# A change to a kernel

A Trainium2 kernel in raw Bass. Each change is traced through the code before it is run; then its result is given, and at the end why.

## The kernel

This version passes the check below. Parts that the changes do not touch are left out, as marked.

~~~python
from contextlib import ExitStack, contextmanager
import concourse.bass as bass
from concourse import mybir
F32 = mybir.dt.float32
F32R = mybir.dt.float32r
I32 = mybir.dt.int32
ALU = mybir.AluOpType
ACT = mybir.ActivationFunctionType
AX = mybir.AxisListType
P = 128
D = 256
DC = D // P
TOK = 128
PAIR = 2 * TOK
# ... lines 15 to 19 left out
    def sem(name):
        made.append(nc.alloc_semaphore(name=f"{tag}_{name}"))
        return made[-1]
# ... lines 23 to 25 left out
class Own:
    def __init__(self, eng, sem):
        self.eng, self.sem, self.n = eng, sem, 0
    def link(self, ins):
        ins.then_inc(self.sem, 1)
        self.n += 1
    def wait(self):
        self.eng.wait_ge(self.sem, self.n)
    def step(self, ins):
        self.link(ins)
        self.wait()
    def clear(self):
        if self.n:
            self.wait()
# ... lines 40 to 48 left out
def rsqrt_guess(own, eng, var, v_eps, half, y):
    own.step(eng.tensor_scalar(v_eps, var, EPS, None, ALU.add))
    own.link(eng.tensor_scalar(half, v_eps, -0.5, None, ALU.mult))
    own.step(eng.tensor_scalar(y.bitcast(I32), v_eps.bitcast(I32), 1, None, ALU.logical_shift_right))
def newton(own, eng, half, y, t):
    for _ in range(3):
        own.step(eng.tensor_tensor(t, y, y, ALU.mult))
        own.step(eng.tensor_tensor(t, t, half, ALU.mult))
        own.step(eng.tensor_scalar(t, t, 1.5, None, ALU.add))
        own.step(eng.tensor_tensor(y, y, t, ALU.mult))
def cross_attention(nc, ident, gate, x_src, x_dst, ctxT, wqT, wkT, wvT, woT, bias, ln2, H, tag):
    B, _, S = ctxT.shape
    HD = wqT.shape[1]
    dh = HD // H
    C = HD // P
    HC = H // C
    G = H // 4
    S2 = S + S % 2
    SCALE = float(dh) ** -0.5
    NP = x_src.shape[0] // PAIR
    PB = NP // B
    TB = 2 * PB
    RING = 4
    MANY = H > 8
    Q_ON_DVE = C > 2
    AHEAD = 3 if ln2 else 2
    QW = C * PAIR
    xs = x_src.rearrange("(n t p) d -> n p t d", t=2, p=P)
    xd = x_dst.rearrange("(n t p) d -> n p t d", t=2, p=P)
    assert PB == RING and 4 * S <= 512 and H % 8 == 0
    with semaphores(nc, tag) as sem, ExitStack() as ctx:
        def sb(name, shape, dt=F32):
            return ctx.enter_context(nc.sbuf_tensor(f"{tag}_{name}", shape, dt))
        wq_raw = sb("wq_raw", [P, DC, HD])
        wq = [sb("wq_hi", [P, DC, HD], F32R), sb("wq_lo", [P, DC, HD], F32R)]
        wo_raw = sb("wo_raw", [P, C, D])
        wo = [sb("wo_hi", [P, C, D], F32R), sb("wo_lo", [P, C, D], F32R)]
        wk = sb("wk", [P, DC, HD])
        wv = sb("wv", [P, DC, HD])
        cx = sb("cx", [P, DC, S])
        one = sb("one", [P, 1])
        head_mask = sb("head_mask", [P, HC])
        qbias = sb("qbias", [P, C])
        kbias = sb("kbias", [P, C])
        vbias = sb("vbias", [S, HD])
        obias = sb("obias", [P, D])
        ln_sb = sb("ln_sb", [P, 2, DC])
        kt = sb("kt", [P, C, S])
        kt_part = [sb("kt_hi", [P, C, S], F32R), sb("kt_lo", [P, C, S], F32R)]
        kblk = [sb("kblk_hi", [P, C, HC, S], F32R), sb("kblk_lo", [P, C, HC, S], F32R)]
        vt = sb("vt", [S, HD])
        vpad = [sb("vpad_hi", [P, H * P + P], F32R), sb("vpad_lo", [P, H * P + P], F32R)]
        x = sb("x", [P, RING, 2, D])
        res = sb("res", [P, RING, 2, D])
        stats = sb("stats", [P, 4, 6])
        mv = sb("mv", [P, 2, 2, 2])
        rs = sb("rs", [P, 2, 4, 2])
        xn = sb("xn", [P, 2, 2, D])
        xt = sb("xt", [P, DC, PAIR])
        xt_part = [sb("xt_hi", [P, DC, PAIR], F32R), sb("xt_lo", [P, DC, PAIR], F32R)]
        qt = sb("qt", [P, C, PAIR])
        q_part = [sb("q_hi", [P, 2, C, PAIR], F32R), sb("q_lo", [P, 2, C, PAIR], F32R)]
        prob = sb("prob", [P, 2, H, S2])
        half_sum = sb("half_sum", [P, 2, H, S2 // 2])
        negmax = sb("negmax", [P, H])
        rsum = sb("rsum", [P, 2, 2, H])
        rwide = sb("rwide", [P, 2, HD])
        pt = [sb("pt_hi", [P, 2, H, PAIR], F32R), sb("pt_lo", [P, 2, H, PAIR], F32R)]
        ot = sb("ot", [P, C, PAIR])
        rt = sb("rt", [P, C, PAIR])
        o_part = [sb("o_hi", [P, C, PAIR], F32R), sb("o_lo", [P, C, PAIR], F32R)]
        ps_s = ctx.enter_context(nc.psum_tensor(f"{tag}_ps_s", [P, G, 512], F32))
        ps_t = ctx.enter_context(nc.psum_tensor(f"{tag}_ps_t", [P, 2, 512], F32))
        ps_o = ctx.enter_context(nc.psum_tensor(f"{tag}_ps_o", [P, C, PAIR], F32))
        ps_m = ctx.enter_context(nc.psum_tensor(f"{tag}_ps_m", [P, 512 * max(1, C // 2)], F32))
        def diag(v):
            step = P + dh
            return [v[0:S, c * HC * P:c * HC * P + HC * step].rearrange("s (j w) -> s j w", w=step)[:, :, 0:dh]
                    for c in range(C)]
        s_w = [sem(f"w{i}") for i in range(6)]
        s_small = sem("small")
        s_ctx = sem("ctx")
# ... lines 131 to 136 stand in the diff
        ln_done = ln2_done if ln2 else ln1
        e_xt, e_q, e_s, e_t, e_pv, e_rt, e_o, e_k, e_v = (sem(n) for n in (
            "pe_xt", "pe_q", "pe_s", "pe_t", "pe_pv", "pe_rt", "pe_o", "pe_k", "pe_v"))
        xt_raw, xt_hi, xt_lo = sem("xt_raw"), sem("s_xt_hi"), sem("s_xt_lo")
        qt_raw, q_hi, q_lo = sem("qt_raw"), sem("s_q_hi"), sem("s_q_lo")
        kt_raw, kt_hi, kt_lo, kb_hi, kb_lo = (sem(n) for n in ("s_kt", "s_kt_hi", "s_kt_lo", "s_kb_hi", "s_kb_lo"))
        vt_raw, v_hi, v_lo = sem("s_vt"), sem("s_v_hi"), sem("s_v_lo")
        d_sub, a_exp, d_r = sem("sub"), sem("exp"), sem("r")
        p_sum, r_biased = sem("p_sum"), sem("r_biased")
        t_hi, t_lo = sem("t_hi"), sem("t_lo")
        r_wide, rt_copied = sem("r_wide"), sem("rt_copied")
        o_raw, o_hi, o_lo, d_fin = sem("o_raw"), sem("s_o_hi"), sem("s_o_lo"), sem("fin")
        own_v, own_a, own_p = sem("own_v"), sem("own_a"), sem("own_p")
        def batches(eng, body, own=None):
            body(0, True)
            if own:
                own.clear()
            with eng.Fori(1, B) as b:
                body(b, False)
                if own:
                    own.clear()
        def q_low(eng, n, par):
            eng.wait_ge(q_hi, n + 1)
            eng.tensor_tensor(q_part[1][:, par, :, :], qt[:, :, :], q_part[0][:, par, :, :],
                              ALU.subtract).then_inc(q_lo, 1)
        block = ctx.enter_context(nc.Block())
        @block.sync
        def _(sp):
            def load_x(n, at):
                sp.dma_start(x[:, at % RING, :, :], xs[n]).then_inc(x_in[at % RING], 16)
            def load_ctx(b):
                sp.dma_start(cx[:, :, :], ctxT[b].rearrange("(c p) s -> p c s", p=P)).then_inc(s_ctx, 16)
            load_x(0, 0)
            load_ctx(0)
            for i, (dst, src) in enumerate(((wk, wkT), (wv, wvT), (wq_raw, wqT), (wo_raw, woT))):
                sp.dma_start(dst[:, :, :], src.rearrange("(c p) n -> p c n", p=P)).then_inc(s_w[i], 16)
            small = []
            if bias:
                bq, bk, bv, bo = bias
                small += [(qbias[:, :], bq),
                          (kbias[:, :], bk),
                          (vbias[:, :], spread(bv.rearrange("(a n) -> a n", a=1), 0, S)),
                          (obias[:, :], spread(bo.rearrange("(a n) -> a n", a=1), 0, P))]
            if ln2:
                small += [(ln_sb[:, i, :], v) for i, v in enumerate(ln2)]
            for dst, src in small:
                sp.dma_start(dst, src).then_inc(s_small, 16)
            for n in range(1, AHEAD + 1):
                load_x(n, n)
            def store(n, p):
                sp.wait_ge(d_fin, n + 1)
                sp.dma_start(xd[n], res[:, p % RING, :, :]).then_inc(x_out[p % RING], 16)
            def body(b, first, last=False):
                for p in range(PB):
                    n = PB * b + p
                    if p == 1:
                        sp.wait_ge(e_v, b + 1)
                        load_ctx(0 if last else b + 1)
                    if not first:
                        sp.wait_ge(x_out[p], 16 * b)
                    sp.dma_start(res[:, p, :, :], xs[n]).then_inc(r_in[p], 16)
                    m = p + AHEAD + 1
                    if not (first and m < RING):
                        sp.wait_ge(ln1, n + AHEAD - 2)
                    load_x(m - PB if last and m >= PB else n + AHEAD + 1, m)
                    if not (first and p < 2):
                        store(n - 2, p - 2)
            body(0, True)
            with sp.Fori(1, B - 1) as b:
                body(b, False)
            body(B - 1, False, True)
            for n in (NP - 2, NP - 1):
                store(n, n)
            for i in range(RING):
                sp.wait_ge(x_out[i], 16 * B)
                sp.wait_ge(x_in[i], 16 * len(range(i, NP + AHEAD + 1, RING)))
        @block.tensor
        def _(pe):
            def k_proj(b, t):
                pe.wait_ge(s_ctx, 16 * b + 16)
                for c in range(C):
                    for k in range(DC):
                        mm = pe.matmul(ps_m[:, c * S:(c + 1) * S], wk[:, k, c * P:(c + 1) * P], cx[:, k, :],
                                       start=k == 0, stop=k == DC - 1)
                mm.then_inc(e_k, 1)
            def v_proj():
                for k in range(DC):
                    mm = pe.matmul(ps_m[0:S, 0:HD], cx[:, k, :], wv[:, k, :], start=k == 0, stop=k == DC - 1)
# ... lines 225 to 243 left out
            def scores(n, t, T):
                par = (t // 2) % 2
                cols = slice((t % 2) * TOK, (t % 2) * TOK + TOK)
                for g in range(G):
                    per = min(HC, 4)
                    for j in range(4 // per):
                        h = 4 * g + j * per
                        c = h // HC
                        for i, (a, kk) in enumerate(split_passes(q_part, kblk)):
                            mm = pe.matmul(ps_s[:, g, j * per * S:(j + 1) * per * S], a[:, par, c, cols],
# ... lines 254 to 256 left out
            def p_transpose(T, t, half):
                pe.wait_ge(a_exp, T + 1)
                for g in range(G // 2 * half, G // 2 * (half + 1)):
# ... lines 260 to 262 left out
                    for j in range(4):
                        mm = pe.transpose(ps_t[0:S, g % 2, j * TOK:(j + 1) * TOK],
                                          prob[:, t % 2, 4 * g + j, 0:S], ident[:, :])
                    mm.then_inc(e_t, 1)
            def pv(n, par, part):
                if part == 0:
                    pe.wait_ge(t_lo, G * (2 * n + 1) + G // 2)
                elif part == 2:
                    pe.wait_ge(t_lo, G * (2 * n + 2))
                for h in range(H // 4 * part, H // 4 * (part + 1)):
                    c, j = divmod(h, HC)
                    for i, (v, a) in enumerate(split_passes(vpad, pt)):
                        mm = pe.matmul(ps_o[:, c, :], v[:, h * P:(h + 1) * P], a[:, par, h, :],
                                       start=j == 0 and i == 0, stop=j == HC - 1 and i == 2)
                if part == 3:
# ... lines 278 to 376 left out
            pe.wait_ge(d_fin, n - 1)
            r_transpose(n - 1)
            pv(n - 1, (n - 1) % 2, 3)
            pe.wait_ge(rt_copied, n)
            out_proj(n - 1)
        @block.scalar
        def _(act):
            own = Own(act, own_a)
            def x_parts(n):
                act.wait_ge(e_xt, n + 1)
                if not (isinstance(n, int) and n == 0):
                    act.wait_ge(xt_lo, n)
                for c in range(DC):
                    src = ps_m[:, c * PAIR:(c + 1) * PAIR]
                    if ln2:
                        ins = act.activation(xt[:, c, :], src, ACT.Identity, bias=ln_sb[:, 1, c:c + 1],
                                             scale=ln_sb[:, 0, c:c + 1])
                    else:
                        ins = act.activation(xt[:, c, :], src, ACT.Copy)
                ins.then_inc(xt_raw, 1)
                act.wait_ge(xt_raw, n + 1)
                if not (isinstance(n, int) and n == 0):
                    act.wait_ge(e_q, n)
                act.activation(xt_part[0][:, :, :], xt[:, :, :], ACT.Copy).then_inc(xt_hi, 1)
            def q_parts(n, par):
                act.wait_ge(e_q, n + 1)
                if not (isinstance(n, int) and n == 0):
                    act.wait_ge(q_lo, n)
                for c in range(C):
                    src = ps_m[:, c * PAIR:(c + 1) * PAIR]
                    if bias:
                        ins = act.activation(qt[:, c, :], src, ACT.Identity, bias=qbias[:, c:c + 1], scale=SCALE)
                    else:
                        ins = act.activation(qt[:, c, :], src, ACT.Copy, scale=SCALE)
                ins.then_inc(qt_raw, 1)
                act.wait_ge(qt_raw, n + 1)
                act.activation(q_part[0][:, par, :, :], qt[:, :, :], ACT.Copy).then_inc(q_hi, 1)
            def k_parts(b):
                act.wait_ge(e_k, b + 1)
                if not (isinstance(b, int) and b == 0):
                    act.wait_ge(kt_lo, b)
                    act.wait_ge(kb_hi, b)
                for c in range(C):
                    src = ps_m[:, c * S:(c + 1) * S]
                    if bias:
                        ins = act.activation(kt[:, c, :], src, ACT.Identity, bias=kbias[:, c:c + 1], scale=1.0)
                    else:
                        ins = act.activation(kt[:, c, :], src, ACT.Copy)
                ins.then_inc(kt_raw, 1)
                act.wait_ge(kt_raw, b + 1)
                act.activation(kt_part[0][:, :, :], kt[:, :, :], ACT.Copy).then_inc(kt_hi, 1)
            def v_parts(b, n):
                act.wait_ge(vt_raw, b + 1)
                if n is not None:
                    act.wait_ge(e_pv, n)
                for c, dst in enumerate(diag(vpad[0])):
                    ins = act.activation(dst, vt[:, c * P:(c + 1) * P].rearrange("s (j w) -> s j w", w=dh), ACT.Copy)
                ins.then_inc(v_hi, 1)
            def prob_hi(T, par, t, half):
                for g in range(G // 2 * half, G // 2 * (half + 1)):
                    act.wait_ge(e_t, G * T + g + 1)
                    dst = pt[0][0:S, par, 4 * g:4 * g + 4, t * TOK:(t + 1) * TOK]
                    act.activation(dst, ps_t[0:S, g % 2, :].rearrange("s (h q) -> s h q", h=4),
                                   ACT.Copy).then_inc(t_hi, 1)
            def exp(T, t):
                act.wait_ge(d_sub, T + 1)
                act.activation(prob[:, t, :, 0:S], prob[:, t, :, 0:S], ACT.Exp).then_inc(a_exp, 1)
            def rt_copy(n):
                act.wait_ge(e_rt, n + 1)
                if not (isinstance(n, int) and n == 0):
                    act.wait_ge(o_raw, n)
                act.activation(rt[:, :, :], ps_m[:, 0:QW].rearrange("p (c q) -> p c q", c=C),
                               ACT.Copy).then_inc(rt_copied, 1)
            def out_hi(n):
                act.wait_ge(o_raw, n + 1)
                if not (isinstance(n, int) and n == 0):
                    act.wait_ge(e_o, n)
                act.activation(o_part[0][:, :, :], ot[:, :, :], ACT.Copy).then_inc(o_hi, 1)
            if small_n := 16 * ((4 if bias else 0) + (2 if ln2 else 0)):
                act.wait_ge(s_small, small_n)
# ... lines 457 to 463 stand in the diff
                act.activation(hi[0][:, :, :], raw[:, :, :], ACT.Copy).then_inc(w_hi, 1)
            x_parts(0)
            q_parts(0, 0)
            def body(b, first):
                for p in range(PB):
                    n = PB * b + p
                    T = 2 * n
                    one_before, two_before = not first or p >= 1, not first or p >= 2
                    if one_before:
                        if not first or p >= 3:
                            act.wait_ge(e_pv, n - 2)
                        prob_hi(T - 1, (p - 1) % 2, 1, 0)
                    if two_before:
                        out_hi(n - 2)
                    x_parts(n + 1)
                    if one_before:
                        prob_hi(T - 1, (p - 1) % 2, 1, 1)
                    if p == PB - 1:
                        k_parts(b + 1)
                    exp(T, 0)
                    if two_before:
                        act.wait_ge(e_pv, n - 1)
                    prob_hi(T, p % 2, 0, 0)
                    if not MANY:
                        exp(T + 1, 1)
                    q_parts(n + 1, (p + 1) % 2)
                    prob_hi(T, p % 2, 0, 1)
                    if one_before:
                        rt_copy(n - 1)
                    if MANY:
                        exp(T + 1, 1)
# ... lines 495 to 500 stand in the diff
            out_hi(n - 2)
            prob_hi(2 * n - 1, (n - 1) % 2, 1, 1)
            rt_copy(n - 1)
            out_hi(n - 1)
        @block.gpsimd
        def _(pool):
            own = Own(pool, own_p)
            own.link(pool.memset(one[:, :], 1.0))
            own.step(pool.memset(head_mask[:, :], 1.0))
            own.step(pool.affine_select(out=head_mask[:, :], in_=head_mask[:, :], compare_op=ALU.is_ge, fill=0.0,
                                        base=0, pattern=[[-dh, HC]], channel_multiplier=1))
            pool.affine_select(out=head_mask[:, :], in_=head_mask[:, :], compare_op=ALU.is_ge, fill=0.0,
                               base=dh - 1, pattern=[[dh, HC]], channel_multiplier=-1).then_inc(s_const, 1)
            def root(n, par):
                pool.wait_ge(stat, n + 1)
                at = slice(0, 2) if ln2 else slice(par, par + 1)
                newton(own, pool, rs[:, at, 1, :], rs[:, at, 2, :], rs[:, at, 3, :])
                pool.sem_inc(root_done, 1)
            def x_low(n):
                pool.wait_ge(xt_hi, n + 1)
                pool.tensor_tensor(xt_part[1][:, :, :], xt[:, :, :], xt_part[0][:, :, :],
                                   ALU.subtract).then_inc(xt_lo, 1)
            def o_low(n):
                pool.wait_ge(o_hi, n + 1)
                if not (isinstance(n, int) and n == 0):
                    pool.wait_ge(e_o, n)
                pool.tensor_tensor(o_part[1][:, :, :], ot[:, :, :], o_part[0][:, :, :],
                                   ALU.subtract).then_inc(o_lo, 1)
            def widen(n, par, t):
                pool.wait_ge(d_r, 2 * n + t + 1)
                if not (isinstance(n, int) and n == 0):
                    pool.wait_ge(e_rt, n)
                pool.tensor_tensor(rwide[:, t, :].rearrange("p (h w) -> p h w", w=dh),
                                   spread(rsum[:, par, t, :].unsqueeze(2), 2, dh),
                                   one[:, :].unsqueeze(2).broadcast_to([P, H, dh]), ALU.mult).then_inc(r_wide, 1)
            def k_low(b):
                pool.wait_ge(kt_hi, b + 1)
                if not (isinstance(b, int) and b == 0):
                    pool.wait_ge(kb_lo, b)
                pool.tensor_tensor(kt_part[1][:, :, :], kt[:, :, :], kt_part[0][:, :, :],
                                   ALU.subtract).then_inc(kt_lo, 1)
            def k_block_low(b, T):
                pool.wait_ge(kt_lo, b + 1)
                if T is not None:
                    pool.wait_ge(e_s, T)
                for c in range(C):
                    ins = pool.tensor_tensor(kblk[1][:, c, :, :], spread(kt_part[1][:, c, :].unsqueeze(1), 1, HC),
                                             spread(head_mask[:, :].unsqueeze(2), 2, S), ALU.mult)
                ins.then_inc(kb_lo, 1)
            def fold(T, t):
                if MANY:
                    pool.wait_ge(a_exp, T + 1)
                    if not (isinstance(T, int) and T < 2):
                        pool.wait_ge(d_r, T - 1)
                    pool.tensor_tensor(half_sum[:, t, :, :], prob[:, t, :, 0:S2 // 2], prob[:, t, :, S2 // 2:S2],
                                       ALU.add).then_inc(p_sum, 1)
            def add_bias(n, at, times):
                if bias:
                    pool.wait_ge(r_in[at], 16 * times)
                    pool.tensor_tensor(res[:, at, :, :], res[:, at, :, :], spread(obias[:, :].unsqueeze(1), 1, 2),
                                       ALU.add).then_inc(r_biased, 1)
            def v_low(b):
                pool.wait_ge(v_hi, b + 1)
                for c, (hi, lo) in enumerate(zip(diag(vpad[0]), diag(vpad[1]))):
# ... lines 565 to 571 stand in the diff
            v_low(0)
            root(1, 1)
            x_low(0)
            if not Q_ON_DVE:
                q_low(pool, 0, 0)
            if ln2:
                root(2, 0)
            def body(b, first):
                for p in range(PB):
                    n = PB * b + p
                    T = 2 * n
                    one_before, two_before = not first or p >= 1, not first or p >= 2
                    if two_before:
                        o_low(n - 2)
                    if one_before:
                        widen(n - 1, (p - 1) % 2, 0)
                        fold(T - 1, 1)
                    x_low(n + 1)
                    if one_before:
                        widen(n - 1, (p - 1) % 2, 1)
                    root(n + AHEAD, (p + AHEAD) % 2)
                    if p == PB - 1:
                        k_low(b + 1)
                    fold(T, 0)
                    if not Q_ON_DVE:
                        q_low(pool, n + 1, (p + 1) % 2)
                    if p == PB - 1:
                        k_block_low(b + 1, 2 * n + 2)
                    if p == 0 and not first:
                        v_low(b)
                    if one_before:
                        add_bias(n - 1, (p - 1) % RING, b + (1 if p else 0))
            if bias:
                pool.wait_ge(s_small, 16 * 4)
                own.step(pool.tensor_scalar(obias[:, :], obias[:, :], gate, None, ALU.mult))
            own.clear()
            batches(pool, body, own)
            o_low(NP - 2)
            widen(NP - 1, (NP - 1) % 2, 0)
            fold(2 * NP - 1, 1)
            widen(NP - 1, (NP - 1) % 2, 1)
            add_bias(NP - 1, RING - 1, B)
            o_low(NP - 1)
        @block.vector
        def _(dve):
            own = Own(dve, own_v)
            def ln_stats(n, par, at, times, second=True):
                dve.wait_ge(x_in[at], 16 * times)
                second = second and ln2
                sources = [(x[:, at, :, :], par)]
                if second:
                    dve.wait_ge(ln1, n)
                    sources.append((xn[:, 1 - par, :, :], 1 - par))
                if not (isinstance(n, int) and n < 2):
                    dve.wait_ge(ln_done, n - 1)
                for i, (src, _) in enumerate(sources):
                    for t in range(2):
                        own.link(dve.bn_stats(stats[:, 2 * i + t, :], src[:, t, :]))
                own.wait()
                for i, (_, q) in enumerate(sources):
                    for t in range(2):
                        own.link(dve.bn_aggr(mv[:, q, t, :], stats[:, 2 * i + t, :]))
                own.wait()
                q = slice(0, 2) if second else slice(par, par + 1)
                rsqrt_guess(own, dve, mv[:, q, :, 1], rs[:, q, 0, :], rs[:, q, 1, :], rs[:, q, 2, :])
                dve.tensor_scalar(rs[:, q, 2, :].bitcast(I32), rs[:, q, 2, :].bitcast(I32), -1, RSQRT_MAGIC,
                                  ALU.mult, ALU.add).then_inc(stat, 1)
            def layer_norm(n, par, src, done):
                for t in range(2):
                    ins = dve.tensor_scalar(xn[:, par, t, :], src[:, t, :], mv[:, par, t, 0:1],
                                            rs[:, par, 2, t:t + 1], ALU.subtract, ALU.mult)
                ins.then_inc(done, 1)
            def layer_norm_1(n, par, at):
                dve.wait_ge(root_done, n + 1)
                if not (isinstance(n, int) and n < 2):
                    dve.wait_ge(e_xt, n - 1)
                layer_norm(n, par, x[:, at, :, :], ln1)
            def layer_norm_2(n, par):
                if ln2:
                    dve.wait_ge(root_done, n + 2)
                    layer_norm(n, par, xn[:, par, :, :], ln2_done)
            def v_bias(b):
                dve.wait_ge(e_v, b + 1)
                if not (isinstance(b, int) and b == 0):
                    dve.wait_ge(v_lo, b)
                if bias:
                    dve.tensor_tensor(vt[:, :], ps_m[0:S, 0:HD], vbias[:, :], ALU.add).then_inc(vt_raw, 1)
                else:
                    dve.tensor_copy(vt[:, :], ps_m[0:S, 0:HD]).then_inc(vt_raw, 1)
            def k_block(b, T):
                dve.wait_ge(kt_hi, b + 1)
                if T is not None:
                    dve.wait_ge(e_s, T)
                for c in range(C):
                    ins = dve.tensor_tensor(kblk[0][:, c, :, :], spread(kt_part[0][:, c, :].unsqueeze(1), 1, HC),
                                            spread(head_mask[:, :].unsqueeze(2), 2, S), ALU.mult)
                ins.then_inc(kb_hi, 1)
            sc = ps_s[:, :, 0:4 * S].rearrange("p g (h s) -> p g h s", h=4)
            def shift(T, t):
                dve.wait_ge(e_s, T + 1)
                own.step(dve.tensor_reduce(negmax[:, :].rearrange("p (g h) -> p g h", h=4), sc, AX.X, ALU.max,
                                           negate=True))
                if not (isinstance(T, int) and T < 2):
                    dve.wait_ge(e_t, G * (T - 1))
                dve.tensor_tensor(prob[:, t, :, 0:S].rearrange("p (g h) s -> p g h s", h=4), sc,
                                  spread(negmax[:, :].rearrange("p (g h) -> p g h", h=4).unsqueeze(3), 3, S),
                                  ALU.add).then_inc(d_sub, 1)
            def prob_lo(T, par, t, half):
                for g in range(G // 2 * half, G // 2 * (half + 1)):
                    dve.wait_ge(t_hi, G * T + g + 1)
                    cols = slice(t * TOK, (t + 1) * TOK)
                    dve.tensor_tensor(pt[1][0:S, par, 4 * g:4 * g + 4, cols],
                                      ps_t[0:S, g % 2, :].rearrange("s (h q) -> s h q", h=4),
                                      pt[0][0:S, par, 4 * g:4 * g + 4, cols], ALU.subtract).then_inc(t_lo, 1)
            def recip_sum(T, par, t):
                if MANY:
                    dve.wait_ge(p_sum, T + 1)
                else:
                    dve.wait_ge(a_exp, T + 1)
                own.step(dve.tensor_reduce(rsum[:, par, t, :], half_sum[:, t, :, :] if MANY else prob[:, t, :, 0:S],
                                           AX.X, ALU.add))
                dve.reciprocal(rsum[:, par, t, :], rsum[:, par, t, :]).then_inc(d_r, 1)
            def normalize(n):
                dve.wait_ge(e_pv, n + 1)
                dve.wait_ge(rt_copied, n + 1)
                if not (isinstance(n, int) and n == 0):
                    dve.wait_ge(o_lo, n)
                dve.tensor_tensor(ot[:, :, :], ps_o[:, :, :], rt[:, :, :], ALU.mult).then_inc(o_raw, 1)
            def residual(n, at, times):
                dve.wait_ge(e_o, n + 1)
                if bias:
                    dve.wait_ge(r_biased, n + 1)
                else:
                    dve.wait_ge(r_in[at], 16 * times)
                src = ps_m[:, 0:2 * D].rearrange("p (t d) -> p t d", t=2)
                dve.scalar_tensor_tensor(out=res[:, at, :, :], in0=src, scalar=gate, in1=res[:, at, :, :],
                                         op0=ALU.mult, op1=ALU.add).then_inc(d_fin, 1)
            own.link(dve.memset(rs[:, :, :, :], 1.0))
            own.link(dve.memset(vpad[0][:, :].bitcast(F32), 0.0))
            own.link(dve.memset(vpad[1][:, :].bitcast(F32), 0.0))
            own.wait()
# ... lines 713 to 722 stand in the diff
            if bias:
                dve.wait_ge(s_small, 16 * 4)
            v_bias(0)
            ln_stats(1, 1, 1, 1)
            layer_norm_2(0, 0)
            for i, (part, raw) in enumerate(((wq, wq_raw), (wo, wo_raw))):
                dve.wait_ge(w_hi, i + 1)
                dve.tensor_tensor(part[1][:, :, :], raw[:, :, :], part[0][:, :, :], ALU.subtract).then_inc(w_lo, 1)
            layer_norm_1(1, 1, 1)
            if Q_ON_DVE:
                q_low(dve, 0, 0)
# ... lines 734 to 739 stand in the diff
                    T = 2 * n
                    m = p + AHEAD
                    one_before, two_before = not first or p >= 1, not first or p >= 2
                    layer_norm_2(n + 1, (p + 1) % 2)
                    if two_before:
                        normalize(n - 2)
                    if one_before:
                        if not first or p >= 3:
                            dve.wait_ge(e_pv, n - 2)
                        prob_lo(T - 1, (p - 1) % 2, 1, 0)
                    shift(T, 0)
                    if one_before and MANY:
                        recip_sum(T - 1, (p - 1) % 2, 1)
                    if one_before:
                        prob_lo(T - 1, (p - 1) % 2, 1, 1)
                    if not MANY:
                        recip_sum(T, p % 2, 0)
                    ln_stats(n + AHEAD, m % 2, m % RING, b + 1 + m // RING)
                    if two_before:
                        residual(n - 2, (p - 2) % RING, b + p // 2)
                        dve.wait_ge(e_pv, n - 1)
                    prob_lo(T, p % 2, 0, 0)
                    shift(T + 1, 1)
                    if MANY:
                        recip_sum(T, p % 2, 0)
                    if p == PB - 1:
                        k_block(b + 1, 2 * n + 2)
                    if Q_ON_DVE:
                        q_low(dve, n + 1, (p + 1) % 2)
                    prob_lo(T, p % 2, 0, 1)
                    layer_norm_1(n + AHEAD, m % 2, m % RING)
                    if not MANY:
                        recip_sum(T + 1, p % 2, 1)
                    if p == 0 and not first:
                        v_bias(b)
            own.clear()
            batches(dve, body, own)
            n = NP
            normalize(n - 2)
            if MANY:
                recip_sum(2 * n - 1, (n - 1) % 2, 1)
            prob_lo(2 * n - 1, (n - 1) % 2, 1, 0)
            prob_lo(2 * n - 1, (n - 1) % 2, 1, 1)
            residual(n - 2, RING - 2, B)
            normalize(n - 1)
            residual(n - 1, RING - 1, B)
WCH = 1024
class FfnWeights:
    def __init__(self, w1T, w2T, h1T, h2T, w3T):
        self.K = {"w1": w1T.shape[0] // P, "w2": w2T.shape[0] // P, "h1": h1T.shape[0] // P,
                  "h2": h2T.shape[0] // P, "w3": w3T.shape[0] // P}
        self.src = []
        self.at = {}
        col = 0
        for name, w in (("w1", w1T), ("w2", w2T), ("h1", h1T), ("h2", h2T), ("w3", w3T)):
            self.at[name] = (col, w.shape[1])
            per = WCH // w.shape[1]
            for k in range(0, self.K[name], per):
                self.src.append(w[k * P:(k + per) * P, :].rearrange("(k p) n -> p k n", p=P))
            col += self.K[name] * w.shape[1]
        self.cols = col
        assert col == WCH * len(self.src)
    def chunk(self, w, name, k, a, b):
        at, width = self.at[name]
        return w[:, at + k * width + a:at + k * width + b]
def feed_forward(nc, ident, gate, x_src, x_dst, fw, w, scales, s3, exact, tag):
    BT = 4
    BLK = BT * TOK
    NB = x_src.shape[0] // BLK
    HC = fw.K["h1"]
    XR = 2
    xs = x_src.rearrange("(n t p) d -> n p t d", t=BT, p=P)
    xd = x_dst.rearrange("(n t p) d -> n p t d", t=BT, p=P)
    ADT = F32R if exact else F32
    PARTS = 2 if exact else 1
    U = 2 * HC
    with semaphores(nc, tag) as sem, ExitStack() as ctx:
        def sb(name, shape, dt=F32):
            return ctx.enter_context(nc.sbuf_tensor(f"{tag}_{name}", shape, dt))
        x = sb("x", [P, XR, BT, D])
# ... lines 820 to 838 left out
        e_y, d_y, rooted = sem("pe_y"), sem("y_done"), sem("root")
# ... lines 840 to 842 left out
        def blocks(eng, body, own=None, end=NB // XR):
# ... lines 844 to 972 left out
        def _(pool):
            own = Own(pool, own_p)
            def root(b):
                pool.wait_ge(stat, b + 1)
                newton(own, pool, rs[:, 1, :], rs[:, 2, :], rs[:, 3, :])
                pool.sem_inc(rooted, 1)
# ... lines 979 to 983 left out
            root(0)
            x_low(0)
            def body(b, u, i, first):
                root(b + 1)
# ... lines 988 to 991 left out
        def _(dve):
            own = Own(dve, own_v)
            def ln_stats(b, at, times):
                dve.wait_ge(x_in[at], 16 * times)
                if not (isinstance(b, int) and b == 0):
                    dve.wait_ge(ln, b)
                for t in range(BT):
                    own.link(dve.bn_stats(stats[:, t, :], x[:, at, t, :]))
                own.wait()
                for t in range(BT):
                    own.link(dve.bn_aggr(mv[:, t, :], stats[:, t, :]))
                own.wait()
                rsqrt_guess(own, dve, mv[:, :, 1], rs[:, 0, :], rs[:, 1, :], rs[:, 2, :])
                dve.tensor_scalar(rs[:, 2, :].bitcast(I32), rs[:, 2, :].bitcast(I32), -1, RSQRT_MAGIC,
                                  ALU.mult, ALU.add).then_inc(stat, 1)
# ... lines 1007 to 1019 left out
            ln_stats(0, 0, 1)
            layer_norm(0, 0)
            def body(b, u_, i, first):
# ... lines 1023 to 1033 left out
                for u in range(U):
# ... lines 1035 to 1039 left out
                    if u == HC // 2:
                        ln_stats(b + 1, 1 - u_, i + 1 if u_ == 0 else i + 2)
# ... lines 1042 to 1053 left out
def self_attention(nc, ident, gate, x_src, x_dst, wq_src, wk_src, wv_src, ws_src, wo_src, bo_src, B, H, topk):
    N = x_src.shape[0] // B
    NT = N // TOK
    KC = N // P
# ... lines 1058 to 1093 left out
    with semaphores(nc, "E") as sem, ExitStack() as ctx:
# ... lines 1095 to 1115 left out
        pt = [sb("pt_hi", [P, 2, KC, PAIR], F32R), sb("pt_lo", [P, 2, KC, PAIR], F32R)]
# ... lines 1117 to 1127 left out
        before, equal = (wwide[:, :, :, :].rearrange("p n t w -> p (n t w)")[:, i * NT * H * H:(i + 1) * NT * H * H]
                         .rearrange("p (t i j) -> p t i j", i=H, j=H) for i in range(2))
        rank = sb("rank", [P, NT, H])
        one = sb("one", [P, 1])
# ... lines 1132 to 1142 left out
        stat, rooted, ln = sem("stat"), sem("root"), sem("ln")
# ... lines 1144 to 1154 left out
        def batches(eng, body, own=None, waits=True):
# ... lines 1156 to 1178 left out
        def _(sp):
# ... lines 1180 to 1196 left out
            def body(b, ahead):
# ... lines 1198 to 1212 left out
                sp.sem_inc(xb_free, 1)
            sp.sem_inc(xb_free, 1)
# ... lines 1215 to 1218 left out
        def _(pe):
# ... lines 1220 to 1316 left out
            def pv(u, half, b):
# ... lines 1318 to 1321 left out
                for i in range(KC // 2 * half, KC // 2 * (half + 1)):
                    for n, a in enumerate(pt):
# ... lines 1324 to 1404 left out
        def dve_item(dve, kind, arg, done, par, src=ps_m):
            if kind == "k":
                cols = slice(arg[-1] * 512, arg[-1] * 512 + 512)
                dve.tensor_tensor(kk[64:P, par, 0, cols], src[0:64, :], kk[0:64, par, 0, cols], ALU.subtract)
                ins = dve.tensor_tensor(kk[0:64, par, 1, cols], src[64:P, :], kk[64:P, par, 1, cols], ALU.subtract)
            elif kind == "q":
                j, n = arg[-2:]
                cols = slice(n * 512, (n + 1) * 512)
                ins = dve.scalar_tensor_tensor(out=qq[1][:, par, j, cols], in0=src[:, :], scalar=SCALE,
                                               in1=qq[0][:, par, j, cols], op0=ALU.mult, op1=ALU.subtract)
            else:
                n = arg[-1]
                ins = dve.tensor_tensor(vv[:, par, 4 * n:4 * n + 4, :, dh:P],
# ... lines 1418 to 1421 left out
        def _(act):
# ... lines 1423 to 1440 left out
            def prob_hi(v, b):
# ... lines 1442 to 1444 left out
                for g in range(2):
                    act.wait_ge(e_t, 2 * SLOTS * b + 2 * v + g + 1)
                    act.activation(pt[0][:, u % 2, 4 * g:4 * g + 4, (v % 2) * TOK:(v % 2 + 1) * TOK],
# ... lines 1448 to 1507 left out
        def _(pool):
# ... lines 1509 to 1517 left out
            def root(q, n):
                pool.wait_ge(stat, n + 1)
                newton(own, pool, rs[:, q % 2, 1, :], rs[:, q % 2, 2, :], rs[:, q % 2, 3, :])
                pool.sem_inc(rooted, 1)
# ... lines 1522 to 1539 left out
            own.link(pool.memset(one[:, :], 1.0))
# ... lines 1541 to 1543 left out
            root(0, 0)
            root(1, 1)
            split_weights(1)
            for q in range(PT_):
                convert(q, q)
                if q + 2 < PT_:
                    root(q + 2, q + 2)
            pool.wait_ge(wo_hi, 1)
            pool.tensor_tensor(wo[1][:, :, :], wo_raw, wo[0][:, :, :], ALU.subtract).then_inc(wo_lo, 1)
            def body(b):
                for v in range(SLOTS):
# ... lines 1555 to 1557 left out
                    if v in ln_at:
                        q = ln_at[v]
                        root(q, PT_ * b + PT_ + q)
# ... lines 1561 to 1570 left out
        def _(dve):
            own = Own(dve, own_v)
            def ln_stats(q, n, times):
                dve.wait_ge(xp_in[q % 2], 16 * times)
                if not (isinstance(n, int) and n < 2):
                    dve.wait_ge(ln, n - 1)
                for t in range(2):
                    own.link(dve.bn_stats(stats[:, t, :], xp[:, q % 2, t, :]))
                own.wait()
                for t in range(2):
                    own.link(dve.bn_aggr(mv[:, q % 2, t, :], stats[:, t, :]))
                own.wait()
                rsqrt_guess(own, dve, mv[:, q % 2, :, 1], rs[:, q % 2, 0, :], rs[:, q % 2, 1, :], rs[:, q % 2, 2, :])
                dve.tensor_scalar(rs[:, q % 2, 2, :].bitcast(I32), rs[:, q % 2, 2, :].bitcast(I32), -1, RSQRT_MAGIC,
                                  ALU.mult, ALU.add).then_inc(stat, 1)
# ... lines 1586 to 1597 left out
            def choose(step, b):
# ... lines 1599 to 1602 left out
                else:
                    own.wait()
# ... lines 1605 to 1608 left out
                elif step == 2:
                    ins = dve.tensor_tensor(before, other, mine, ALU.is_gt)
                elif step == 3:
                    ins = dve.tensor_tensor(equal, other, mine, ALU.is_equal)
                elif step == 4:
                    ins = dve.tensor_tensor(equal, equal, spread(lower[:, :, :].unsqueeze(1), 1, NT), ALU.mult)
                elif step == 5:
                    ins = dve.tensor_tensor(before, before, equal, ALU.add)
                elif step == 6:
                    ins = dve.tensor_reduce(rank[:, :, :], before, AX.X, ALU.add)
                else:
                    ins = dve.scalar_tensor_tensor(out=chosen[:, :, :], in0=rank[:, :, :], scalar=float(topk),
                                                   in1=score[:, :, :], op0=ALU.is_lt, op1=ALU.mult)
                if step < CHOOSE_STEPS - 1:
                    own.link(ins)
                else:
                    ins.then_inc(d_chosen, 1)
            def prob_lo(v, b):
                u = v // 2
                for g in range(2):
                    dve.wait_ge(t_hi, 2 * SLOTS * b + 2 * v + g + 1)
                    at = (slice(None), u % 2, slice(4 * g, 4 * g + 4), slice((v % 2) * TOK, (v % 2 + 1) * TOK))
                    dve.tensor_tensor(pt[1][at], ps_t[:, g, :, :], pt[0][at], ALU.subtract).then_inc(t_lo, 1)
# ... lines 1632 to 1666 left out
            for q in range(2):
                ln_stats(q, q, 1)
            for q in range(PT_):
                layer_norm(q, q, lambda: dve.wait_ge(pre_pe, q - 1) if q >= 2 else None)
                if q + 2 < PT_:
                    ln_stats(q + 2, q + 2, 2)
# ... lines 1673 to 1678 left out
            dve.sem_inc(batch_done, 1)
            dve.sem_inc(o_read, 1)
            def body(b):
                for v in range(SLOTS):
# ... lines 1683 to 1689 left out
                    if v in ln_at:
                        q = ln_at[v]
                        ln_stats(q, PT_ * b + PT_ + q, (b + 1) * (PT_ // 2) + q // 2 + 1)
# ... lines 1693 to 1711 left out
                dve.sem_inc(batch_done, 1)
# ... lines 1713 to 1715 left out
                dve.sem_inc(o_read, 1)
# ... lines 1717 to 1819 left out
def constants(nc, ident, gates, g_xattn, g_ffn):
    with semaphores(nc, "S") as sem, nc.Block() as block:
# ... lines 1822 to 1839 left out
def gated_layers(nc, t, only=None):
# ... lines 1841 to 1899 left out
~~~

## The check

Each version is built for the chip and then run in the instruction-level simulator with its race detector on. The run must end, and the outputs must be finite and agree with the reference within bounds. A version can fail by a data race, a semaphore race, a deadlock, NaN or inf, wrong values, a read of memory that it has not written, or a refusal by the build. The simulator fills memory that was never written with NaN and refuses most reads of bytes that still belong to an earlier tile.

## Change 1, to the kernel above

~~~diff
--- before.py
+++ after.py
@@ -131,6 +131,7 @@
         x_in = [sem(f"x_in{i}") for i in range(RING)]
         r_in = [sem(f"r_in{i}") for i in range(RING)]
         x_out = [sem(f"x_out{i}") for i in range(RING)]
+        s_pt_zeros = [sem("pt_hi_zeroed"), sem("pt_lo_zeroed")]
         s_const, s_zeros = sem("head_mask_made"), sem("vpad_zeroed")
         w_hi, w_lo, s_qb = sem("w_hi"), sem("w_lo"), sem("qb")
         stat, root_done, ln1, ln2_done = (sem(n) for n in ("stat", "root", "ln1", "ln2_done"))
@@ -457,7 +458,7 @@
             if bias:
                 own.step(act.activation(qbias[:, :], qbias[:, :], ACT.Copy, scale=SCALE))
             k_parts(0)
-            act.wait_ge(s_zeros, 2)
+            act.wait_ge(s_zeros, 1)
             v_parts(0, None)
             for i, (hi, raw) in enumerate(((wq, wq_raw), (wo, wo_raw))):
                 act.wait_ge(s_w[2 + i], 16)
@@ -495,6 +496,7 @@
                     if p == 0 and not first:
                         v_parts(b, n)
             own.clear()
+            act.wait_ge(s_pt_zeros[0], 1)
             batches(act, body, own)
             n = NP
             prob_hi(2 * n - 1, (n - 1) % 2, 1, 0)
@@ -565,7 +567,9 @@
                     ins = pool.tensor_tensor(lo, vt[:, c * P:(c + 1) * P].rearrange("s (j w) -> s j w", w=dh),
                                              hi, ALU.subtract)
                 ins.then_inc(v_lo, 1)
+            pool.memset(pt[1][S // 32 * 32:P, :, :, :].bitcast(F32), 0.0).then_inc(s_pt_zeros[1], 1)
             pool.wait_ge(s_const, 1)
+            pool.wait_ge(s_pt_zeros[1], 1)
             root(0, 0)
             k_low(0)
             k_block_low(0, None)
@@ -713,10 +717,6 @@
             dve.sem_inc(s_zeros, 1)
             ln_stats(0, 0, 0, 1, second=False)
             own.link(dve.memset(prob[:, :, :, S:S2], 0.0))
-            for part in pt:
-                own.link(dve.memset(part[S // 32 * 32:P, :, :, :].bitcast(F32), 0.0))
-            own.wait()
-            dve.sem_inc(s_zeros, 1)
             layer_norm_1(0, 0, 0)
             dve.wait_ge(s_const, 1)
             k_block(0, None)
@@ -734,6 +734,8 @@
             if ln2:
                 ln_stats(2, 0, 2, 1)
                 layer_norm_1(2, 0, 2)
+            dve.memset(pt[0][S // 32 * 32:P, :, :, :].bitcast(F32), 0.0).then_inc(s_pt_zeros[0], 1)
+            dve.wait_ge(s_pt_zeros[1], 1)
             def body(b, first):
                 for p in range(PB):
                     n = PB * b + p
~~~

### Trace

1. The hunks, in order.
- Hunk 1 adds semaphores `s_pt_zeros[0]` and `s_pt_zeros[1]`.
- Hunk 2 (ScalarE) lowers the wait before `v_parts(0, None)` from `s_zeros` 2 to 1.
- Hunk 3 (ScalarE) adds `act.wait_ge(s_pt_zeros[0], 1)` before `batches`.
- Hunk 4 (GpSimd) adds a memset of `pt[1][S // 32 * 32:P]` and a wait on it after `s_const`.
- Hunk 5 (VectorE) removes both `pt` memsets, one `own.wait()` and the second `dve.sem_inc(s_zeros, 1)`.
- Hunk 6 (VectorE) adds the memset of `pt[0]` at the end of the prologue and a wait on `s_pt_zeros[1]`.

2. `s_zeros`. One increment remains, after `own.wait()` on the `rs` and `vpad` memsets. ScalarE waits for 1, then `v_parts` writes `diag(vpad[0])`. The zeros have landed by then. `v_low` writes `vpad[1]` after `v_hi`, which follows that wait. No other printed line waits on `s_zeros`; the TensorE prologue is left out.

3. The removed `own.wait()`. Which link did it cover? `own.link(dve.memset(prob[:, :, :, S:S2], 0.0))` stays, now without an immediate wait. It writes `prob` padding columns only, untouched by `layer_norm_1(0, 0, 0)`. The next `ln_stats(1, 1, 1, 1)` calls `own.wait()` at the running count `n`, which includes that link, and `own.clear()` follows before the loop. The readers, `fold` through `a_exp` and `d_sub`, come after `shift`, inside the loop. The `rsqrt_guess` outputs feeding `layer_norm_1(0)` go through `stat` and `root_done`, unchanged.

4. Counts of `own_v`. Two links fewer in the prologue; `Own.n` counts in Python, so waits adjust. The new memsets use their own semaphores and leave `own_v`, `own_p` alone. Each `s_pt_zeros` gets exactly one increment, outside any `Fori`, and all waits ask for 1.

5. `pt[0]`. The memset covers partitions `S // 32 * 32` to 127; `prob_hi` writes `pt[0][0:S, ...]`, so up to 31 partitions overlap when S is not a multiple of 32. The first `prob_hi` is `prob_hi(0, 0, 0, 0)` in `body(0, True)`, p = 0, after `act.wait_ge(s_pt_zeros[0], 1)`. The increment rides on the memset itself. `prob_lo` reads `pt[0][0:S]` on VectorE after `t_hi`, which follows that wait. TensorE `pv` reads all 128 partitions after `t_lo`, so memset, `t_hi`, `t_lo`, matmul form one chain.

6. `pt[1]`. GpSimd zeroes the same partitions; VectorE's `prob_lo` first writes `pt[1][0:S]` at p = 0, after `dve.wait_ge(s_pt_zeros[1], 1)`. `pv` part 0 at n = 0 waits `t_lo` ≥ G + G // 2, produced after that wait. Partitions below `S // 32 * 32` are written by `prob_hi` and `prob_lo` as before; coverage of `pt` is unchanged.

7. Legality on GpSimd. The operand is SBUF, not PSUM. The start partition is a multiple of 32, and the fp32 view starts 4-byte aligned. With `4 * S <= 512`, S ≤ 128; the odd-S padding (`S2`) suggests a value such as 77, giving partitions 64 to 127. The Trainium skill, "GPSIMD Engine Reference", lists `memset` among GpSimd's operations and says core k serves partitions 16k to 16k+15; 64 to 127 are cores 4 to 7. The value of S is not printed. How the builder treats a GpSimd write through an F32 view of an F32R tensor, the Trainium skill does not say.

8. Neighbours on GpSimd. Before the memset stand the two `affine_select`s on `head_mask`; different tensor, no overlap. The same page warns that consecutive GpSimd instructions are no barrier between cores; the memset reads nothing, and `pool.wait_ge(s_pt_zeros[1], 1)` holds `root(0, 0)` until it completes.

9. Neighbours on VectorE. The new memset follows `layer_norm_1(2, 0, 2)`, or `q_low`/`layer_norm_1(1, 1, 1)` without `ln2`; these write `xn` and `q_part`. Next comes `own.clear()` and `layer_norm_2(1, 1)`. None touches `pt[0]`.

10. Deadlock? ScalarE's new wait needs VectorE to finish its prologue. What does that prologue need from ScalarE? `kt_hi` 1, `w_hi` 1 and 2, `q_hi` 1 (with `Q_ON_DVE`), all issued before the wait. With `ln2`: `ln_stats(2)` needs `x_in[2]` 16, `ln1` 2, `ln2_done` 1; `layer_norm_1(2)` needs `root_done` 3 and `e_xt` 1. `root(2, 0)` on GpSimd follows `v_low(0)` (`v_hi`) and `x_low(0)` (`xt_hi`), both from ScalarE's prologue. `e_xt` 1 is already required by `x_parts(0)` before the wait. The GpSimd memset depends on nothing, so both waits on `s_pt_zeros[1]` are met. No cycle closes.

11. Weighing. No fault follows from the printed lines. The riskiest new access is the late VectorE memset of `pt[0]` against the first `prob_hi` write on overlapping partitions, closed by `act.wait_ge(s_pt_zeros[0], 1)`; its twin on `pt[1]` is closed by `dve.wait_ge(s_pt_zeros[1], 1)`. The residual doubt lies in the unprinted TensorE prologue and the builder's view of the GpSimd memset. The version should pass.

Verdict before the run: it passes the check (chance of passing: 85 in 100).

### Result

The version failed with a data race.

~~~text
RaceCondition: Serialization hazard (Pool instruction with Q7 core 4 writing SBUF partitions 64-79 then Pool instruction with Q7 core 0 writing SBUF partitions 64-79): the earlier instruction is Pool instruction #11 and engine Pool is only synchronized with Pool instructions through #10 when the current instruction issues; two Q7 cores both reading, or both writing, the same 16 SBUF partitions at the same time can corrupt data and hang the Pool engine (seen on trn2 hardware). Make the Pool engine wait for the earlier instruction's completion before it issues the current one.
Earlier instruction:
I-2302 :  PL TensorScalarAffineSelect wait:S[A_own_p]>=3 out=[dt.float32@A_head_mask_set:[[8, 128], [1, 8]]] in=[R[Pool_zero], dt.float32@A_head_mask_set:[[8, 128], [1, 8]]] base=15 pattern=[[16, 8]] channel_multiplier=-1 compare_op=AluOpType.is_ge fill_value=nan  update:S[A_head_mask_made]++1
Current instruction:
I-2303 :  PL Memset out=[dt.float32@A_pt_lo_set+524288:[[8192, 64], [1, 8192]]] mode=Const constant=0  update:S[A_pt_lo_zeroed]++1
~~~

## Trying a fix

The message sets Pool instruction #11, the second `affine_select` on `head_mask`, against the `memset` of `pt[1]`. The first covers 128 partitions from 0, so Q7 core 4 writes 64-79. The second covers 64 partitions from `S // 32 * 32` = 64; cores are counted from that start, so core 0 writes 64-79. Different tensors do not help: the conflict is between cores on one group of 16 partitions. Pool is synchronized only through #10, because the change put the `memset` before `pool.wait_ge(s_const, 1)`, and #11 increments exactly `s_const`. As the message puts it, the repair is to make Pool wait for #11 before it issues the `memset`. Moving the `memset` below the existing wait does that with no new count. The wait on `s_pt_zeros[1]` already separates it from `root(0, 0)`; the moved VectorE `memset` has no Q7 cores.

~~~diff
--- before.py
+++ after.py
@@ -568,6 +568,6 @@
                                              hi, ALU.subtract)
                 ins.then_inc(v_lo, 1)
+            pool.wait_ge(s_const, 1)
             pool.memset(pt[1][S // 32 * 32:P, :, :, :].bitcast(F32), 0.0).then_inc(s_pt_zeros[1], 1)
-            pool.wait_ge(s_const, 1)
             pool.wait_ge(s_pt_zeros[1], 1)
             root(0, 0)
~~~

`s_const` reaches 1 only when instruction #11 completes, and the earlier Pool instructions are covered by `own_p` 3. The `memset` then runs alone, and its own wait holds back everything after it. Counts and space stay the same, and the wait on `s_const` depends on nothing outside Pool, so no deadlock is added. The remaining risk is a second fault from the lowered `s_zeros` wait or from the left-out TensorE prologue, which the early stop could have hidden. Chance of passing: 90 in 100.

The patched version passed the check.

The run confirms that the moved `memset` clears the reported hazard and that no second fault shows in the simulator; the patched version was not run on a chip. The patch cures the fault, since `s_const` is incremented by the second `affine_select` itself. It gives up only the overlap of that instruction with the `memset`. The lowered `s_zeros` wait passed together with the rest.

## Why change 1 failed

The deciding rule comes from the message: two Q7 cores must not both write, or both read, the same 16 partitions at once, whatever the tensors.

Before the change the second `affine_select` was followed directly by `pool.wait_ge(s_const, 1)`, and both `pt` memsets ran on VectorE, so no GpSimd instruction could meet it.

The message says corruption and hangs were seen on trn2. The case was not run on a chip.

The trace in hindsight. Step 8 visited the very pair and closed it wrongly: "different tensor, no overlap ... the memset reads nothing". It tested only for shared bytes and for a read after another core's write. It checked the wait after the memset but not the missing one before it, although hunk 4 of the diff shows the memset inserted above `pool.wait_ge(s_const, 1)`.

Step 7's "64 to 127 are cores 4 to 7" is false for this memset: the cores are counted from the operand's start partition. The step took the mapping without asking whether it holds for an instruction that does not start at partition 0. The guessed range, 64 to 127, was right.

Step 11 therefore named the wrong riskiest access: the GpSimd memset appears there as a doubt about the builder and as the twin on `pt[1]`, never against its GpSimd neighbour. The trace named no fault, and the patched version showed no second one.

To carry over. When a GpSimd compute instruction is added or moved, count the cores from the start partition of each operand, for it and for every GpSimd instruction that no wait or explicit drain separates from it. Where two different cores would both read, or both write, the same 16 partitions, a wait on the earlier instruction's completion or an explicit drain must stand before the later one, even where the tensors differ.
